# A change to a kernel

A Trainium2 kernel in raw Bass. Each change is traced through the code before it is run; then its result is given, and at the end why.

## The inputs

The reference program's inputs, by name, type and shape:

~~~text
L0_attn_x: float32 [2, 1024, 512]
L0_attn_Wq: float32 [512, 512]
L0_attn_Wk: float32 [128, 512]
L0_attn_Wv: float32 [128, 512]
L0_attn_memory: float32 [128, 128]
L0_attn_memory_norm: float32 [128, 1]
L0_attn_memory_weight: float32 [1]
L0_ffn_gate_w: float32 [512, 8]
L0_ffn_w0: float32 [8, 512, 1024]
L0_ffn_w1: float32 [8, 512, 1024]
L0_ffn_wo: float32 [8, 1024, 512]
L0_ffn_decoder_segment_ids: int32 [4, 512]
L0_ffn_decoder_positions: int32 [4, 512]
L0_c: float32 [2, 512]
L0_wmod: float32 [512, 3072]
~~~

## The kernel

This version passes the check below. Parts that the changes do not touch are left out, as marked.

~~~python
from contextlib import ExitStack
import concourse.bass as bass
from concourse import mybir
F32 = mybir.dt.float32
BF16 = mybir.dt.bfloat16
F32R = mybir.dt.float32r
I32 = mybir.dt.int32
ALU = mybir.AluOpType
ACT = mybir.ActivationFunctionType
AX = mybir.AxisListType.X
P = 128
BATCH, SEQ, D = 2, 1024, 512
TILES = BATCH * SEQ // P
TPB = SEQ // P
KD = D // P
NQ, NH, DH = 4, 8, 16
KV = NH * DH
GROUPS = BATCH * NH
# ... lines 19 to 21 left out
CHUNK = 512
STEPS = (SEQ // CHUNK) * TPB
EXPERTS, HIDDEN = 8, 1024
KH = HIDDEN // P
SLOT_TILES = 2 * TILES + EXPERTS - 1
EPS = 1e-5
# ... lines 28 to 34 left out
    def done(self, instruction):
        instruction.then_inc(self.semaphore, 1)
        self.count += 1
    def sync(self):
        self.engine.wait_ge(self.semaphore, self.base + self.count)
class Core:
    def __init__(self, nc, stack):
        self.nc, self.stack = nc, stack
        self.psum = stack.enter_context(nc.psum_tensor("psum", [P, 8, 512], F32))
    def sb(self, name, shape, dtype=F32):
        return self.stack.enter_context(self.nc.sbuf_tensor(name, shape, dtype))
    def place_arena(self):
        self.base = -(-self.nc.sbuf_base // 64) * 64
        self.arena = self.place("arena", 0, [ARENA])
    def place(self, name, word, shape, dtype=F32):
        return self.nc.alloc_sbuf_tensor_at(name, [P] + shape, dtype, offset=self.base + 4 * word)
    def sem(self, name):
        return self.stack.enter_context(self.nc.semaphore(name))
    def at(self, word, shape, dtype=F32):
        n = 1
        for s in shape:
            n *= s
        words = n if dtype is not BF16 else n // 2
        assert word + words <= ARENA
        view = self.arena[:, word:word + words]
        if dtype is not F32:
            view = view.bitcast(dtype)
        if len(shape) > 1:
            names = "abcd"[:len(shape)]
            view = view.rearrange(f"p ({' '.join(names)}) -> p {' '.join(names)}",
                                  **dict(zip(names[1:], shape[1:])))
        return view
ARENA = 35072
AT_PARTS = 5120 + 2 * NQ * CHUNK
AT_KV = 16384
AT_Q = AT_KV + TILES * 2 * KV
AT_STAGE = AT_Q + TILES * D
AT_MOD = ARENA
AT_X = AT_MOD + BATCH * 6 * D
AT_GATE_ATT = AT_X + TILES * D
MATRIX = KD * HIDDEN
CUT = 2 * MATRIX + MATRIX // 2
AT_WO = 2 * 2 * CUT
# ... lines 78 to 84 stand in the diff
    w_high = core.place("wqkv_high", 3 * KD * D, [KD, WIDTH], F32R)
    hT = core.place("hT_parts", AT_STAGE + 1024, [2, 2, KD, P], F32R)
    LOW, HIGH = 0, 1
# ... lines 88 to 101 stand in the diff
    ps_eluT = core.psum[:, 3, :]
    ps_mem = core.psum[:, 4:6, :].rearrange("p b (g n) -> p (b g) n", g=2)
    ps_mod = core.psum[:, 6:8, :]
    c_loaded, mw_loaded, consts_loaded, wqkv_loaded, memn_loaded = (
        core.sem(n) for n in ("c_loaded", "mw_loaded", "consts_loaded", "wqkv_loaded", "memn_loaded"))
    x_loaded = [core.sem(f"x_loaded{b}") for b in range(BATCH)]
    wmod_loaded = [core.sem(f"wmod_loaded{n}") for n in range(3)]
    wmod_b_loaded = core.sem("wmod_b_loaded")
    exp_c, exp_mw, silu_ready, mod_psum, mod_stored, mod_signed = (
        core.sem(n) for n in ("exp_c", "exp_mw", "silu_ready", "mod_psum", "mod_stored", "mod_signed"))
    var_ready, std_ready, h_ready, hT_psum, high_ready, low_ready, q_psum, kv_psum, q_stored, kv_stored = (
        core.sem(n) for n in ("var_ready", "std_ready", "h_ready", "hT_psum", "h_high_ready", "h_low_ready", "q_psum",
                              "kv_psum", "q_stored", "kv_stored"))
    min_ready, exp_ready, elu_ready, eluT_psum, eluT_ready, mem_psum, mem_used = (
        core.sem(n) for n in ("min_ready", "exp_ready", "elu_ready", "eluT_psum", "eluT_ready",
                              "mem_psum", "mem_used"))
# ... lines 118 to 124 stand in the diff
            sp.dma_start(m.c_cols[:, :], dram.c).then_inc(c_loaded, 16)
            sp.dma_start(m.mw[:, 0:1], dram.mw.partition_broadcast(P)).then_inc(mw_loaded, 16)
            sp.dma_start(m.consts[:, :], dram.consts).then_inc(consts_loaded, 16)
            xs = dram.x.rearrange("(i p) d -> p i d", p=P)
            wm = dram.wmod.rearrange("(k p) (n d) -> n p k d", p=P, n=6)
            sp.dma_start(wmod[:, SCALE_A], wm[SCALE_A]).then_inc(wmod_loaded[SCALE_A], 16)
# ... lines 131 to 143 stand in the diff
            sp.wait_ge(slots_zeroed, 16)
# ... lines 145 to 154 stand in the diff
            pool.drain()
            nc.gpsimd.tensor_scalar(sign, sign, -1.0, None, ALU.add)
            pool.drain()
            nc.gpsimd.tensor_tensor(g, g, sign, ALU.mult)
            pool.drain()
            nc.gpsimd.tensor_scalar(g, g, 0.25, None, ALU.max)
            pool.drain()
            nc.gpsimd.tensor_tensor(m.gate_b[:, :, :], g, sign, ALU.mult)
            pool.drain()
        @block.scalar
        def _(act):
            act.wait_ge(c_loaded, 16)
            nc.scalar.activation(m.c_exp[:, :], m.c_cols[:, :], ACT.Exp, scale=-1.0).then_inc(exp_c, 1)
            act.wait_ge(mw_loaded, 16)
            nc.scalar.activation(m.mw[:, 1:2], m.mw[:, 0:1], ACT.Exp, scale=-1.0).then_inc(exp_mw, 1)
            act.wait_ge(consts_loaded, 16)
            nc.scalar.copy(m.ident16[:, :], m.ident[:, :])
            def keep_modulation(pieces):
                for n in pieces:
                    for b in range(BATCH):
                        act.wait_ge(mod_psum, 2 * n + b + 1)
# ... lines 176 to 190 stand in the diff
                nc.scalar.copy(hT[:, u, HIGH], ps_hT.rearrange("p (k s) -> p k s", k=KD)).then_inc(high_ready, 1)
            def store_tile(i):
                act.wait_ge(q_psum, i + 1)
                nc.scalar.copy(m.q[:, i, :], ps_q).then_inc(q_stored, 1)
                act.wait_ge(kv_psum, i + 1)
                nc.scalar.copy(m.kv[:, i, :], ps_kv).then_inc(kv_stored, 1)
            def elu_exp(i):
                act.wait_ge(min_ready, i + 1)
                nc.scalar.activation(q_min, q_min, ACT.Exp).then_inc(exp_ready, 1)
# ... lines 200 to 206 stand in the diff
                store_tile(i)
                elu_turned(i - 1)
            keep_modulation((2,))
            turned_tile(0, 0)
# ... lines 211 to 220 stand in the diff
            elu_turned(TILES - 2)
            elu_exp(TILES - 1)
            elu_turned(TILES - 1)
        @block.vector
        def _(dve):
            own = Chain(dve, dve_own)
            dve.wait_ge(exp_c, 1)
            own.done(nc.vector.tensor_scalar(m.c_exp[:, :], m.c_exp[:, :], 1.0, None, ALU.add))
            own.sync()
            own.done(nc.vector.reciprocal(m.c_exp[:, :], m.c_exp[:, :]))
            own.sync()
            own.done(nc.vector.tensor_tensor(m.c_exp[:, :], m.c_exp[:, :], m.c_cols[:, :], ALU.mult))
            own.sync()
            nc.vector.tensor_copy(
                silu_c, m.c_exp[:, :].rearrange("p (k b) -> p b k", b=BATCH)[:, :, :, None]
                .to_broadcast([P, BATCH, KD, P])).then_inc(silu_ready, 1)
            dve.wait_ge(exp_mw, 1)
            own.done(nc.vector.tensor_scalar(m.mw[:, 1:2], m.mw[:, 1:2], 1.0, None, ALU.add))
            own.sync()
# ... lines 240 to 258 stand in the diff
                own.done(nc.vector.tensor_scalar(mod_tmp, g, 0.0, 2.0, ALU.is_ge, ALU.mult))
                own.sync()
                own.done(nc.vector.tensor_scalar(mod_tmp, mod_tmp, -1.0, None, ALU.add))
                own.done(nc.vector.scalar_tensor_tensor(g, g, -1.0, g, ALU.mult, ALU.max))
                own.sync()
                own.done(nc.vector.scalar_tensor_tensor(g, g, 0.25, mod_tmp, ALU.max, ALU.mult))
                own.sync()
                own.done(nc.vector.tensor_scalar(m.gate_mem[:, :, :], g, m.mw[:, 2:3], None, ALU.mult))
                own.done(nc.vector.tensor_scalar(m.gate_att[:, :, :], g, m.mw[:, 3:4], None, ALU.mult))
                own.sync()
            def normalise(i, u, own):
                wait(dve, hT_psum, i - 1)
                own.done(nc.vector.scalar_tensor_tensor(
                    h_tok[u], m.x[:, i, :], m.mean[:, bass.ds(i, 1)], m.mod[:, i // TPB, SCALE_A, :],
                    ALU.subtract, ALU.mult))
                own.sync()
                nc.vector.scalar_tensor_tensor(
                    h_tok[u], h_tok[u], m.rstd[:, bass.ds(i, 1)], m.mod[:, i // TPB, SHIFT_A, :],
                    ALU.mult, ALU.add).then_inc(h_ready, 1)
            def low_part(i, u):
# ... lines 279 to 294 stand in the diff
                own.sync()
                for g in range(NQ):
                    last = nc.vector.scalar_tensor_tensor(
                        mem_out[:, g * KV:(g + 1) * KV], ps_mem[:, g, 0:KV], m.mem_den[:, g:g + 1],
                        m.gate_mem[:, i // TPB, g * KV:(g + 1) * KV], ALU.mult, ALU.mult)
                last.then_inc(mem_used, 1)
                dve.wait_ge(mem_used, i + 1)
# ... lines 302 to 324 stand in the diff
                step(2 * j + 1, 1, in_loop)
# ... lines 326 to 335 stand in the diff
        def _(pe):
            pe.wait_ge(silu_ready, 1)
            def modulate(pieces):
                for n in pieces:
                    pe.wait_ge(wmod_loaded[order[n]], 16)
                    for b in range(BATCH):
                        wait(pe, mod_stored, 2 * (n - 1) + b + 1)
                        for k in range(KD):
# ... lines 344 to 356 stand in the diff
                for k in range(KD):
                    last = nc.tensor.transpose(ps_hT[:, k * P:(k + 1) * P], h_tok[u][:, k * P:(k + 1) * P],
                                               m.ident)
                last.then_inc(hT_psum, 1)
            def project(ps, u, columns, done):
                for k in range(KD):
                    for p, (h_part, w) in enumerate(((HIGH, w_high), (HIGH, w_low), (LOW, w_high))):
                        last = nc.tensor.matmul(ps, hT[:, u, h_part, k, :], w[:, k, columns],
                                                start=k + p == 0, stop=k == KD - 1 and p == 2)
                last.then_inc(done, 1)
            def project_q(i, u):
                pe.wait_ge(low_ready, i + 1)
                wait(pe, q_stored, i)
                project(ps_q, u, slice(0, D), q_psum)
            def project_kv(i, u):
                wait(pe, kv_stored, i)
                project(ps_kv, u, slice(D, WIDTH), kv_psum)
            def turn_elu(i):
                pe.wait_ge(elu_ready, i + 1)
                wait(pe, eluT_ready, i)
                for g in range(NQ):
                    last = nc.tensor.transpose(ps_eluT[:, g * P:(g + 1) * P], elu[:, g * P:(g + 1) * P], m.ident)
                last.then_inc(eluT_psum, 1)
            def remember(i):
                pe.wait_ge(eluT_ready, i + 1)
                wait(pe, mem_used, i)
                for g in range(NQ):
                    last = nc.tensor.matmul(ps_mem[:, g, 0:KV + 1], eluT[:, g, :], memn[:, 0:KV + 1],
# ... lines 385 to 393 left out
            pe.wait_ge(consts_loaded, 16)
            turn_tile(0, 0)
            pe.wait_ge(memn_loaded, 16)
            turn_tile(1, 1)
            pe.wait_ge(w_low_ready, 1)
            project_q(0, 0)
            project_kv(0, 0)
            turn_tile(2, 0)
# ... lines 402 to 411 stand in the diff
            project_kv(TILES - 1, 1)
            turn_elu(TILES - 2)
# ... lines 414 to 429 stand in the diff
    k = m.kv[:, bass.ds(b * TPB, TPB), bass.ds(h * DH, DH)]
    qp = m.q_parts.rearrange("p t g (j d) -> p t g j d", j=PARTS)
    kp = m.k_parts.rearrange("p t (j d) -> p t j d", j=PARTS)
    nc.gpsimd.tensor_copy(qp[:, :, :, 0, :], q)
    nc.gpsimd.tensor_copy(kp[:, :, 0, :], k)
    pool.drain()
    nc.gpsimd.tensor_tensor(m.rest, q, qp[:, :, :, 0, :], ALU.subtract)
    nc.gpsimd.tensor_tensor(m.rest_k, k, kp[:, :, 0, :], ALU.subtract)
# ... lines 438 to 445 left out
    nc.gpsimd.tensor_tensor(qp[:, :, :, 5, :], m.rest, qp[:, :, :, 3, :], ALU.subtract)
    nc.gpsimd.tensor_tensor(kp[:, :, 2, :], m.rest_k, kp[:, :, 1, :], ALU.subtract)
# ... lines 448 to 450 left out
def attention_order(now, ahead, behind):
    if not now and ahead:
        events = [("turn", 0), ("turn", 1)]
        for head in range(NQ):
            if head < NQ - 1:
# ... lines 456 to 472 left out
    for k in range(STEPS):
        for n in range(NQ + 1):
            if n == NQ and (k or behind):
                events.append(("out", k - 1))
            peak(peaks_in_step.get(k, (1, 1, 1, 1, 0))[n])
            if n < NQ:
                events.append(("score", NQ * k + n))
# ... lines 480 to 484 left out
def attend(nc, core, m, dram):
    q_parts, k_parts = m.q_parts, m.k_parts
    qT = core.at(0, [2, NQ, SEQ], BF16)
    kT = core.at(4096, [2, SEQ], BF16)
    probs = [core.at(5120 + 2048 * u, [NQ, CHUNK]) for u in range(2)]
    values = core.at(12288, [TPB, 32])
# ... lines 491 to 494 left out
    peak_parts = core.at(13152, [4, SHIFT, NQ], BF16)
    shift_T = core.at(13184, [CHUNK], BF16)
    denom = core.at(13440, [4, NQ])
# ... lines 498 to 504 left out
    (in_turn_bank, out_of_turn_bank, peak_psum, peak_used, peak_found, shift_ready,
     shift_loaded, score_psum, exp_done, out_done, values_ready, out_stored, given, taken, kT_ones,
     dve_own) = (
        core.sem(n) for n in (
# ... lines 509 to 526 left out
    with nc.Block() as block:
        @block.sync
        def _(sp):
            def load_shift(n, par, c, passed):
                sp.wait_ge(out_of_turn_bank, passed)
                sp.dma_start(qT[ROWS:ROWS + SHIFT, par, :, c * CHUNK:(c + 1) * CHUNK],
                             shift_T[0:SHIFT * NQ, :]).then_inc(shift_loaded, 16)
# ... lines 534 to 543 left out
        def _(pool):
            def split(n):
                lead_in = isinstance(n, int) and n == 1
                pool.wait_ge(in_turn_bank, turns_before(n - 2) + turn_place(not lead_in, True, NQ))
                pool.wait_ge(kT_ones, 3)
                split_group(nc, pool, m, n)
            def stage_values(n):
# ... lines 551 to 553 left out
                nc.gpsimd.tensor_copy(values[:, :, 0:DH],
                                      m.kv[:, bass.ds(b * TPB, TPB), bass.ds(h * DH + KV, DH)]).then_inc(values_ready, 1)
            def find_shift(n, c, passed):
# ... lines 557 to 560 left out
                nc.gpsimd.tensor_tensor(minus_peak, no_peak, peak, ALU.subtract)
# ... lines 562 to 564 left out
                nc.gpsimd.tensor_tensor(left, whole, part[0], ALU.subtract)
# ... lines 566 to 568 left out
                nc.gpsimd.tensor_tensor(part[2], left, part[1], ALU.subtract).then_inc(shift_ready, 1)
# ... lines 570 to 578 left out
            def add_output(g, c):
# ... lines 580 to 582 left out
                tiles = bass.ds(b * TPB + 4 * c, 4)
                part, into = (v[:, tiles, :].rearrange("p t (h w) -> p t h w", h=NQ)[:, :, :, bass.ds(h * DH, DH)]
                              for v in (m.q, m.x))
                gate = m.gate_att[:, b, :].rearrange("p (h w) -> p h w", h=NQ)[:, :, bass.ds(h * DH, DH)]
                nc.gpsimd.tensor_tensor(part, part, gate[:, None].to_broadcast([P, 4, NQ, DH]), ALU.mult)
                pool.drain()
                nc.gpsimd.tensor_tensor(into, into, part, ALU.add)
# ... lines 590 to 607 left out
        def _(pe):
# ... lines 609 to 613 left out
            def turn(g, now, ahead, behind):
# ... lines 615 to 617 left out
                for what, n in attention_order(now, ahead, behind):
                    if what == "turn":
# ... lines 620 to 622 left out
                        for t in range(TPB):
# ... lines 624 to 627 left out
                    elif what == "shift":
                        into_turn_bank(before, g, takes if before == "give" else passed)
                        pe.wait_ge(shift_ready, 2 * g + (2 if n else 3))
                        for t in range(4):
                            last = nc.tensor.transpose(ps_turn16[0:SHIFT * NQ, t * P:(t + 1) * P],
# ... lines 633 to 646 left out
                    elif what == "score":
                        k, head = n // NQ, n % NQ
                        c, t = k // TPB, k % TPB
# ... lines 650 to 652 left out
                        if n % (NQ * TPB) == 0:
# ... lines 654 to 659 left out
                    elif what == "out":
                        c, t = n // TPB, n % TPB
# ... lines 662 to 665 left out
                        pe.wait_ge(exp_done, UNITS * g + NQ * (n + 1))
                        for head in range(NQ):
                            last = nc.tensor.matmul(ps_out[32 * head:32 * head + 32, :], values[:, t, :],
                                                    probs[n % 2][:, head, :], start=t == 0, stop=t == TPB - 1)
# ... lines 670 to 681 left out
        def _(act):
            def turn(g, *parts):
                passed = turns_before(g)
                par = (g + 1) % 2
                for what, n in attention_order(*parts):
                    if what == "turn":
                        if n != 1:
                            act.wait_ge(in_turn_bank, passed + 1)
                            target = kT[0:ROWS, par, :] if n == 0 else qT[0:ROWS, par, n - 1, :]
                            nc.scalar.copy(target, ps_turn16[0:ROWS, :]).then_inc(out_of_turn_bank, 1)
                        passed = passed + 1
                    elif what == "shift":
                        act.wait_ge(in_turn_bank, passed + 1)
                        wait(act, shift_loaded, 16 * (2 * g + (1 if n else 2)))
                        nc.scalar.copy(shift_T[0:SHIFT * NQ, :], ps_turn16[0:SHIFT * NQ, 0:CHUNK]).then_inc(out_of_turn_bank, 1)
                        passed = passed + 1
                    elif what == "score":
                        k, head = n // NQ, n % NQ
# ... lines 700 to 704 left out
                    elif what == "out" and n in (TPB - 1, -1):
                        act.wait_ge(out_done, STEPS * g + n + 1 + FREE)
                        wait(act, given, 2 * g + n // TPB)
                        nc.scalar.copy(out_T, ps_out).then_inc(out_stored, 1)
# ... lines 709 to 711 left out
        def _(dve):
            def turn(g, *parts):
# ... lines 714 to 716 left out
                for what, n in attention_order(*parts):
# ... lines 718 to 731 left out
                    elif what == "give":
                        dve.wait_ge(given, 2 * g + n + 1)
                        o = ps_turn.rearrange("p (t h w) -> p t h w", t=4, h=NQ)
                        own.done(nc.vector.reciprocal(denom, o[:, :, :, DH]))
# ... lines 736 to 738 left out
                        target = m.q[:, bass.ds(b * TPB + 4 * c, 4), :].rearrange(
                            "p t (h w) -> p t h w", h=NQ)[:, :, :, bass.ds(h * DH, DH)]
                        nc.vector.tensor_tensor(target, o[:, :, :, 0:DH],
                                                denom[:, :, :, None].to_broadcast([P, 4, NQ, DH]),
                                                ALU.mult).then_inc(taken, 1)
# ... lines 744 to 752 left out
def route(nc, core, m, dram):
    RING = 4
    h_tok = [core.at(AT_STAGE + 3584 + 512 * u, [D]) for u in range(RING)]
    hT = [core.at(AT_STAGE + 1024 + 512 * u, [KD, P]) for u in range(2)]
    ps_hT = [core.psum[:, n, :] for n in (0, 6)]
    ps_across = [core.psum[0:EXPERTS, n, 0:2 * P] for n in (1, 3)]
    across = [core.at(AT_STAGE + 5632 + 2 * P * u, [2 * P])[0:EXPERTS] for u in range(2)]
# ... lines 760 to 762 left out
    lg, pick1, pick2, masked, base = (core.at(AT_STAGE + 2048 + 128 * n, [TILES, EXPERTS]) for n in range(5))
    chosen = core.at(AT_STAGE + 2688, [TILES + 1, EXPERTS])
    top1, top2, slot_f, expo = (core.at(AT_STAGE + 2848 + 16 * n, [TILES]) for n in range(4))
    over = core.at(AT_STAGE + 2912, [EXPERTS, 16])
    lower = core.at(AT_STAGE + 3040, [EXPERTS, EXPERTS])
    counts, starts_f = (core.at(AT_STAGE + 3104 + 8 * n, [EXPERTS]) for n in range(2))
    tile_ge = core.at(AT_STAGE + 3120, [SLOT_TILES, EXPERTS - 1])
    tile_f = core.at(AT_STAGE + 3120 + SLOT_TILES * 7, [SLOT_TILES])
    (var_ready, std_ready, h_ready, h_kept, hT_psum, hT_ready, across_psum, across_ready, logit_psum, logit_used, diff_ready,
     exp_ready, chosen_ready, ranked, scattered, x1_kept, dve_own) = (
        core.sem(n) for n in ("var_ready_b", "std_ready_b", "h_ready_b", "h_kept", "hT_psum_b",
                              "hT_ready_b", "across_psum", "across_ready", "logit_psum", "logit_used", "diff_ready", "exp_ready_b",
                              "chosen_ready", "ranked", "scattered", "x1_kept", "dve_own_c"))
    with nc.Block() as block:
# ... lines 777 to 788 left out
                    nc.gpsimd.indirect_dma_start(
                        out=dram.slots_x,
                        out_offset=bass.IndirectOffsetOnAxis(ap=m.slots[:, j, i:i + 1], axis=0),
                        in_=m.q[:, i, :], in_offset=None).then_inc(scattered, 16)
            pool.wait_ge(scattered, 16 * 2 * TILES)
        @block.vector
        def _(dve):
            own = Chain(dve, dve_own)
# ... lines 797 to 804 stand in the diff
            own.sync()
            def normalise(j, own):
                i = RING * j
                for u in range(RING):
                    wait(dve, hT_psum, i + u - RING + 1)
                    wait(dve, h_kept, i + u - RING + 1)
                    own.done(nc.vector.scalar_tensor_tensor(
                        h_tok[u], m.x[:, i + u, :], m.mean[:, bass.ds(i + u, 1)],
                        m.mod[:, (i + u) // TPB, SCALE_B, :], ALU.subtract, ALU.mult))
# ... lines 814 to 816 left out
            def finish(j, u, own):
                i = RING * j
                dve.wait_ge(dve_own, own.base + own.count - (0 if u == RING - 1 else 1))
                nc.vector.scalar_tensor_tensor(
                    h_tok[u], h_tok[u], m.rstd[:, bass.ds(i + u, 1)], m.mod[:, (i + u) // TPB, SHIFT_B, :],
                    ALU.mult, ALU.add).then_inc(h_ready, 1)
# ... lines 823 to 834 left out
            def pick(source, best, one_hot):
# ... lines 836 to 839 left out
                own.done(nc.vector.tensor_tensor(one_hot, one_hot, m.falling[:, None, :].to_broadcast(R), ALU.mult))
# ... lines 841 to 846 left out
            own.done(nc.vector.scalar_tensor_tensor(masked, pick1, -3e38, lg, ALU.mult, ALU.add))
            own.sync()
            pick(masked, top2, pick2)
            nc.vector.tensor_tensor(expo, top2, top1, ALU.subtract).then_inc(diff_ready, 1)
            own.done(nc.vector.memset(chosen[:, TILES, :], 0.0))
            nc.vector.tensor_tensor(chosen[:, 0:TILES, :], pick1, pick2, ALU.add).then_inc(chosen_ready, 1)
            dve.wait_ge(exp_ready, 1)
            own.done(nc.vector.tensor_scalar(top1, expo, 1.0, None, ALU.add))
            own.sync()
            own.done(nc.vector.reciprocal(m.choice[:, 0, :], top1))
            own.sync()
            own.done(nc.vector.tensor_tensor(m.choice[:, 1, :], m.choice[:, 0, :], expo, ALU.mult))
# ... lines 859 to 864 left out
            own.done(nc.vector.tensor_reduce(counts, over, AX, ALU.add))
            own.sync()
            own.done(nc.vector.tensor_tensor(lower, counts[:, None, :].to_broadcast([P, EXPERTS, EXPERTS]),
                                             m.below, ALU.mult))
            own.sync()
            own.done(nc.vector.tensor_reduce(starts_f, lower, AX, ALU.add))
# ... lines 871 to 876 left out
            own.done(nc.vector.tensor_reduce(tile_f, tile_ge, AX, ALU.add))
            own.sync()
            own.done(nc.vector.tensor_copy(m.tile_expert[:, :], tile_f))
            own.done(nc.vector.tensor_scalar(starts_f, starts_f, float(P), None, ALU.mult))
            own.sync()
            own.done(nc.vector.tensor_tensor(base, ps_rank[:, 0:TILES, :], starts_f[:, None, :].to_broadcast(R), ALU.add))
            own.sync()
            for j, one_hot in enumerate((pick1, pick2)):
                own.done(nc.vector.tensor_tensor(masked, one_hot, base, ALU.mult))
                own.sync()
                own.done(nc.vector.tensor_reduce(slot_f, masked, AX, ALU.add))
# ... lines 888 to 892 left out
        def _(act):
            act.wait_ge(var_ready, 1)
            nc.scalar.activation(m.std[:, :], m.var[:, :], ACT.Sqrt).then_inc(std_ready, 1)
            def turned(i, u):
                act.wait_ge(hT_psum, i + 1)
                wait(act, across_psum, i - 1)
                nc.scalar.copy(hT[u], ps_hT[u].rearrange("p (k s) -> p k s", k=KD)).then_inc(hT_ready, 1)
            def keep(i, u):
                act.wait_ge(h_ready, i + 1)
                nc.scalar.copy(m.q[:, i, :], h_tok[u]).then_inc(h_kept, 1)
            def across_kept(n, bank):
                act.wait_ge(across_psum, 2 * n + 2)
                wait(act, logit_psum, n - 1)
                nc.scalar.copy(across[bank], ps_across[bank]).then_inc(across_ready, 1)
# ... lines 907 to 922 left out
        def _(pe):
            pe.wait_ge(m.gate_loaded, 16)
            def turn_tile(i, u):
                pe.wait_ge(h_ready, i + 1)
                wait(pe, hT_ready, i - 1)
                for k in range(KD):
                    last = nc.tensor.transpose(ps_hT[u % 2][:, k * P:(k + 1) * P], h_tok[u][:, k * P:(k + 1) * P], m.ident)
                last.then_inc(hT_psum, 1)
            def logits(i, u, n):
# ... lines 932 to 934 left out
                for k in range(KD):
                    last = nc.tensor.matmul(ps_across[u // 2][:, u % 2 * P:(u % 2 + 1) * P], m.gate[:, k, :],
                                            hT[u % 2][:, k, :], start=k == 0, stop=k == KD - 1)
# ... lines 938 to 971 left out
        at, words = piece
# ... lines 973 to 978 left out
def cut_weights(nc, pool, m, e, pieces, ready):
    for at, words in pieces:
# ... lines 981 to 984 left out
        nc.gpsimd.tensor_tensor(low, raw, high, ALU.subtract)
    pool.drain().then_inc(ready, 1)
def experts(nc, core, m, dram):
    x_rows = core.place("x_rows", AT_ROWS, [2, D])
    hidden = core.place("hidden", AT_ROWS + 2 * D, [2, CHUNK])
    y_rows = core.place("y_rows", AT_ROWS + 2048, [D])
    hiddenT = core.place("hiddenT", AT_ROWS + 2560, [4, P])
    hiddenT_parts = core.place("hiddenT_parts", AT_ROWS + 3072, [2, 4, P], F32R)
    xT = core.place("xT_parts", AT_ROWS + 4096, [2, 2, KD, P], F32R)
# ... lines 994 to 999 left out
    x_loaded = [core.sem(f"x_rows_loaded{u}") for u in range(2)]
    wo_dma = [core.sem(f"wo_dma{u}") for u in range(2)]
    y_out, first_low_ready, half_ready = (core.sem(n) for n in ("y_out", "first_low_ready", "half_ready"))
    (wo_ready, xT_psum, high_ready, low_ready, gate_psum, up_psum, silu_ready, hidden_ready, hT_psum, hT_ready,
     y_psum, y_ready) = (
        core.sem(n) for n in ("wo_ready", "xT_psum", "high_ready", "low_ready", "gate_psum", "up_psum", "silu_ready_m",
# ... lines 1006 to 1009 left out
    with nc.Block() as block:
        @block.sync
        def _(sp):
# ... lines 1013 to 1025 left out
            for e in range(2, EXPERTS):
                tiles = sp.value_load(m.starts[0:1, e - 1:e], min_val=0, max_val=SLOT_TILES)
                sp.wait_ge(up_psum, 2 * tiles + 1)
                load_weights(sp, m, dram, e, (W0, W1))
                sp.wait_ge(y_psum, tiles + 1)
# ... lines 1031 to 1040 left out
        def _(pe):
            def turn_rows(r, u, j):
                pe.wait_ge(x_loaded[u], 16 * (j + 1))
                wait(pe, low_ready, r)
                for k in range(KD):
# ... lines 1046 to 1052 left out
            def widen(r, u, c, buffer):
                wait(pe, hidden_ready, 2 * r - 1 + c)
                for ps, n, psum_sem in ((ps_gate[c], 0, gate_psum), (ps_up[c], 1, up_psum)):
                    for k in range(KD):
                        for p, (x_part, w_part) in enumerate(((HIGH, HIGH), (HIGH, LOW), (LOW, HIGH))):
                            at = w_part * CUT + (n * KD + k) * HIDDEN + c * CHUNK
                            last = nc.tensor.matmul(ps, xT[:, u, x_part, k, :],
                                                    parts[:, buffer, at:at + CHUNK],
                                                    start=k + p == 0, stop=k == KD - 1 and p == 2)
# ... lines 1062 to 1115 left out
        def _(act):
            def load_rows(r, u):
                act.dma_start(x_rows[:, u], slots_x[r]).then_inc(x_loaded[u], 16)
            def turned_rows(r, u, more=True):
                act.wait_ge(xT_psum, r + 1)
                wait(act, up_psum, 2 * (r - 1) + 1 if not isinstance(r, int) or r > 1 else 0)
                nc.scalar.copy(xT[:, u, HIGH], ps_xT.rearrange("p (k s) -> p k s", k=KD)).then_inc(high_ready, 1)
# ... lines 1123 to 1127 left out
            def turned_hidden(r, c):
# ... lines 1129 to 1131 left out
                nc.scalar.copy(target, ps_hT[c].rearrange("p (k s) -> p k s", k=4)).then_inc(hT_ready, 1)
            def store(r):
                act.wait_ge(y_psum, r + 2)
                wait(act, y_out, 16 * r)
                nc.scalar.copy(y_rows[:, :], ps_y).then_inc(y_ready, 1)
# ... lines 1137 to 1164 left out
        def _(dve):
            def low_part(r, u):
                dve.wait_ge(high_ready, r + 1)
                nc.vector.tensor_tensor(xT[:, u, LOW], ps_xT.rearrange("p (k s) -> p k s", k=KD), xT[:, u, HIGH],
                                        ALU.subtract).then_inc(low_ready, 1)
            def first_low(r):
                dve.wait_ge(hT_ready, 2 * r + 1)
                nc.vector.tensor_tensor(hiddenT_parts[:, LOW], ps_hT[0].rearrange("p (k s) -> p k s", k=4),
                                        hiddenT_parts[:, HIGH], ALU.subtract).then_inc(first_low_ready, 1)
            def widened(r):
                for c in range(2):
                    dve.wait_ge(silu_ready, 2 * r + c + 1)
                    dve.wait_ge(up_psum, 2 * r + c + 2)
                    nc.vector.tensor_tensor(hidden[:, c], hidden[:, c], ps_up[c], ALU.mult).then_inc(hidden_ready, 1)
# ... lines 1179 to 1192 left out
def combine(nc, core, m, dram):
    RING = 4
    rows = core.at(0, [RING, 2, D])
    gathered = [core.sem(f"gathered{n}") for n in range(RING)]
    scaled, combined, stored, dve_own = (core.sem(n) for n in ("scaled", "combined", "stored", "dve_own_d"))
    QUARTER = TILES // 4
    x1_loaded = [core.sem(f"x1_loaded{n}") for n in range(4)]
    out = dram.out.rearrange("(i p) d -> p i d", p=P)
    with nc.Block() as block:
        @block.gpsimd
        def _(pool):
            for i in range(TILES):
                wait(pool, combined, i - RING + 1)
                for j in range(2):
                    nc.gpsimd.indirect_dma_start(
                        out=rows[:, i % RING, j, :], out_offset=None, in_=dram.slots_y,
# ... lines 1209 to 1211 left out
        def _(act):
            for i in range(TILES):
                act.wait_ge(gathered[i % RING], 32 * (i // RING + 1))
                row = rows[:, i % RING, 0, :]
                nc.scalar.activation(row, row, ACT.Copy, scale=m.choice[:, 0, i:i + 1]).then_inc(scaled, 1)
        @block.vector
        def _(dve):
            for i in range(TILES):
                own = Chain(dve, dve_own, 2 * i)
                first, second = rows[:, i % RING, 0, :], rows[:, i % RING, 1, :]
                dve.wait_ge(scaled, i + 1)
                own.done(nc.vector.scalar_tensor_tensor(first, second, m.choice[:, 1, i:i + 1], first,
                                                        ALU.mult, ALU.add))
                own.sync()
                own.done(nc.vector.tensor_tensor(first, first, m.gate_b[:, i // TPB, :], ALU.mult))
# ... lines 1227 to 1229 left out
                nc.vector.tensor_tensor(m.x[:, i, :], m.x[:, i, :], first, ALU.add).then_inc(combined, 1)
        @block.sync
        def _(sp):
            x1 = dram.x1.rearrange("(i p) d -> p i d", p=P)
            for n in range(4):
                tiles = slice(n * QUARTER, (n + 1) * QUARTER)
                sp.dma_start(m.x[:, tiles, :], x1[:, tiles, :]).then_inc(x1_loaded[n], 16)
# ... lines 1237 to 1249 left out
def build(nc, dram):
    with ExitStack() as stack:
        core, m = Core(nc, stack), Names()
        width = 3 * P + EXPERTS + 16 + EXPERTS * EXPERTS + SLOT_TILES
        m.consts = core.sb("consts", [P, width])
        m.ident, m.before, m.ones = (m.consts[:, n * P:(n + 1) * P] for n in range(3))
        at = 3 * P
# ... lines 1257 to 1261 left out
        m.gate_b = core.sb("gate_b", [P, BATCH, D])
        m.gate = core.sb("gate", [P, KD, EXPERTS])
        m.c_cols = core.sb("c_cols", [P, KD * BATCH])
        m.c_exp = core.sb("c_exp", [P, KD * BATCH])
        m.mw = core.sb("mw", [P, 4])
        m.mem_den = core.sb("mem_den", [P, NQ])
        m.stats = core.sb("stats", [P, TILES, 6])
        m.mean, m.var, m.std, m.rstd = (core.sb(n, [P, TILES]) for n in ("mean", "var", "std", "rstd"))
# ... lines 1270 to 1273 left out
        m.gate_loaded, m.slots_ready = core.sem("gate_loaded"), core.sem("slots_ready")
        m.ready_to_turn = core.sem("ready_to_turn")
        m.w_dma = [core.sem(f"w_dma{u}") for u in range(2)]
        m.weights_ready = core.sem("weights_ready")
        core.place_arena()
        m.mod = core.place("mod", AT_MOD, [BATCH, 6, D])
        m.x = core.place("x_tokens", AT_X, [TILES, D])
        m.gate_att = core.place("gate_att", AT_GATE_ATT, [BATCH, D])
        m.w_raw = [core.place(f"w_raw{u}", 2 * u * CUT, [CUT]) for u in range(2)]
        m.w_parts = core.place("w_parts", 0, [2, 2, CUT], F32R)
        m.wo = core.place("wo_half", AT_WO, [2, KH // 2, D])
        m.q = core.at(AT_Q, [TILES, D])
        m.kv = core.at(AT_KV, [TILES, 2 * KV])
        m.q_parts = core.at(AT_PARTS, [TPB, NQ, ROWS], BF16)
        m.k_parts = core.at(AT_PARTS + 1536, [TPB, ROWS], BF16)
        m.rest = core.at(AT_PARTS + 1920, [TPB, NQ, DH])
        m.rest_k = core.at(AT_PARTS + 2432, [TPB, DH])
# ... lines 1291 to 1295 left out
def kernel(**inputs):
# ... lines 1297 to 1300 left out
    c = a["c"].T.reshape(KD, P, BATCH).transpose(1, 0, 2).reshape(P, KD * BATCH)
    memn = np.concatenate([a["attn_memory"], a["attn_memory_norm"], a["attn_memory_norm"]], 1)
    arrays = {
        "x": a["attn_x"].reshape(BATCH * SEQ, D),
        "wqkv": np.concatenate([a["attn_Wq"].T, a["attn_Wk"].T, a["attn_Wv"].T], 1),
        "memn": memn, "mw": a["attn_memory_weight"], "gate": a["ffn_gate_w"],
        "w0": a["ffn_w0"], "w1": a["ffn_w1"], "wo": a["ffn_wo"], "c": c, "wmod": a["wmod"],
        "consts": constants(),
    }
    arrays = {k: np.ascontiguousarray(v) for k, v in arrays.items()}
    nc = bacc.Bacc("TRN2", target_bir_lowering=False, num_devices=1)
    dram = Names()
    for name, v in arrays.items():
# ... lines 1314 to 1319 stand in the diff
    result = run_bass_kernel_spmd(nc, [{"in_" + k: v for k, v in arrays.items()}], core_ids=[0])
    return result.results[0]["out"].reshape(BATCH, SEQ, D)
~~~

## The check

Each version is built for the chip and then run in the instruction-level simulator with its race detector on. The run must end, and the outputs must be finite and agree with the reference within bounds. A version can fail by a data race, a semaphore race, a deadlock, NaN or inf, wrong values, a read of memory that it has not written, or a refusal by the build. The simulator fills memory that was never written with NaN and refuses most reads of bytes that still belong to an earlier tile. The race detector takes semaphore waits and drains, with what follows from them, as order. Queue order serves between TensorE's matmuls and transposes, except in the row-tile case below; on another engine it does not order a compute instruction's write after an earlier compute instruction's read, whatever the distance. It also counts as data races, when nothing orders them, two engines on one PSUM bank and 32-partition quadrant, reads included; two matmuls from different row tiles of one tiling mode into one bank and quadrant; and two Pool instructions in which different Q7 cores both read or both write the same 16 partitions, the cores being counted from each operand's start partition. A wait on an engine's compute instruction covers its earlier compute instructions. Most reads of SBUF or PSUM bytes last written under another tensor's name are refused, padding included.

## Change 1, to the kernel above

~~~diff
--- before.py
+++ after.py
@@ -78,7 +78,8 @@
 AT_ROWS = AT_WO + MATRIX
 def modulate_and_project(nc, core, m, dram):
     wmod = core.at(0, [3, KD, D])
-    wmod_b = core.at(0, [6, KD, D // 2])
+    wmod_b = core.at(0, [3, KD, D])
+    rows_b = core.place("rows_b", AT_PARTS, [D])
     WIDTH = D + 2 * KV
     wqkv = core.at(6 * KD * D, [KD, WIDTH])
     w_low = core.place("wqkv_low", 6 * KD * D, [KD, WIDTH], F32R)
@@ -88,14 +89,13 @@
     memn = core.at(AT_STAGE + 6144, [KV + 2])
     h_tok = [core.at(AT_STAGE + 512 * u, [D]) for u in range(2)]
     q_min = core.at(AT_PARTS + 2560, [D])
-    q_max = core.place("q_max", AT_GATE_ATT + BATCH * D, [D])[:, :]
     elu = core.at(AT_STAGE + 3072, [D])
     eluT = core.at(AT_STAGE + 3584, [NQ, P])
     mem_out = core.at(AT_STAGE + 4096, [D])
     m.gate_mem = core.at(AT_STAGE + 4608, [BATCH, D])
     m.zeros = core.at(AT_STAGE + 5632, [D])
     silu_c = core.at(6 * KD * D + KD * WIDTH, [BATCH, KD, P])
-    mod_tmp = core.at(AT_STAGE + 3072, [BATCH, D])
+    mod_tmp = core.at(AT_STAGE + 4096, [BATCH, D])
     ps_hT = core.psum[:, 0, :]
     ps_q = core.psum[:, 1, :]
     ps_kv = core.psum[:, 2, 0:2 * KV]
@@ -118,7 +118,8 @@
     dve_own, zeros_set, slots_zeroed, w_high_ready, w_low_ready = (
         core.sem(n) for n in ("dve_own_a", "zeros_set", "slots_zeroed", "w_high_ready", "w_low_ready"))
     order = [SCALE_A, SHIFT_A, GATE_A]
-    HALF = D // 2
+    rows_psum, rows_ready, rows_kept = (core.sem(n) for n in ("rows_psum", "rows_ready", "rows_kept"))
+    b_spread = [core.sem(f"b_spread{b}") for b in range(BATCH)]
     with nc.Block() as block:
         @block.sync
         def _(sp):
@@ -131,13 +132,19 @@
             sp.dma_start(m.x[:, 0:TPB, :], xs[:, 0:TPB, :]).then_inc(x_loaded[0], 16)
             sp.dma_start(wmod[:, SHIFT_A], wm[SHIFT_A]).then_inc(wmod_loaded[SHIFT_A], 16)
             sp.dma_start(wmod[:, GATE_A], wm[GATE_A]).then_inc(wmod_loaded[GATE_A], 16)
+            sp.dma_start(wqkv, dram.wqkv.rearrange("(k p) n -> p k n", p=P)).then_inc(wqkv_loaded, 16)
             sp.dma_start(m.x[:, TPB:TILES, :], xs[:, TPB:TILES, :]).then_inc(x_loaded[1], 16)
-            sp.dma_start(wqkv, dram.wqkv.rearrange("(k p) n -> p k n", p=P)).then_inc(wqkv_loaded, 16)
             sp.dma_start(memn, dram.memn).then_inc(memn_loaded, 16)
             sp.wait_ge(mod_psum, 2 * len(order))
-            for t in range(6):
-                sp.dma_start(wmod_b[:, t], wm[3 + t // 2][:, :, t % 2 * HALF:(t % 2 + 1) * HALF]).then_inc(wmod_b_loaded, 16)
+            for t in range(3):
+                sp.dma_start(wmod_b[:, t], wm[3 + t]).then_inc(wmod_b_loaded, 16)
             sp.dma_start(m.gate[:, :, :], dram.gate.rearrange("(k p) e -> p k e", p=P)).then_inc(m.gate_loaded, 16)
+            sp.wait_ge(rows_ready, 3)
+            for t in range(3):
+                sp.dma_start(dram.mod_b[:, t, :], rows_b[32 * t:32 * t + BATCH, :]).then_inc(rows_kept, 16)
+            sp.wait_ge(rows_kept, 3 * 16)
+            for b in range(BATCH):
+                sp.dma_start(m.mod[:, b, 3:6, :], dram.mod_b[b].partition_broadcast(P)).then_inc(b_spread[b], 16)
             sp.wait_ge(zeros_set, 1)
             sp.dma_start(dram.slots_x.rearrange("(r p) d -> p r d", p=P),
                          m.zeros[:, None, :].to_broadcast([P, SLOT_TILES, D])).then_inc(slots_zeroed, 16)
@@ -145,10 +152,12 @@
         @block.gpsimd
         def _(pool):
             nc.gpsimd.memset(m.zeros, 0.0).then_inc(zeros_set, 1)
+            pool.wait_ge(rows_kept, 3 * 16)
             pool.wait_ge(q_stored, TPB)
             pool.wait_ge(kv_stored, TPB)
             split_group(nc, pool, m, 0)
-            pool.wait_ge(mod_stored, 2 * 3 + 2 * 6)
+            for b in range(BATCH):
+                pool.wait_ge(b_spread[b], 16)
             scale, g, sign = m.mod[:, :, SCALE_B, :], m.mod[:, :, GATE_B, :], core.at(0, [BATCH, D])
             nc.gpsimd.tensor_scalar(scale, scale, 1.0, None, ALU.add)
             nc.gpsimd.tensor_scalar(sign, g, 0.0, 2.0, ALU.is_ge, ALU.mult)
@@ -176,15 +185,20 @@
                         one = 1.0 if order[n] == SCALE_A else 0.0
                         nc.scalar.activation(m.mod[:, b, order[n], :], ps_mod[:, b, :], ACT.Copy,
                                              bias=one).then_inc(mod_stored, 1)
-            def keep_half(t, b):
-                act.wait_ge(mod_psum, 6 + 2 * t + b + 1)
-                halves = m.mod[:, b].rearrange("p n (h w) -> p (n h) w", h=2)
-                nc.scalar.copy(halves[:, 6 + t, :], ps_mod[:, b, 0:HALF]).then_inc(mod_stored, 1)
-            keep_modulation((0, 1))
+            def keep_rows():
+                act.wait_ge(rows_psum, 1)
+                for t in range(3):
+                    rows = slice(32 * t, 32 * t + BATCH)
+                    nc.scalar.copy(rows_b[rows, :], ps_mod[rows, 0, :]).then_inc(rows_ready, 1)
+            def find_std(b):
+                tiles = slice(b * TPB, (b + 1) * TPB)
+                act.wait_ge(var_ready, b + 1)
+                nc.scalar.activation(m.std[:, tiles], m.var[:, tiles], ACT.Sqrt).then_inc(std_ready, 1)
+            keep_modulation((0,))
+            find_std(0)
+            keep_modulation((1,))
             act.wait_ge(wqkv_loaded, 16)
             nc.scalar.copy(w_high[:, :, :], wqkv).then_inc(w_high_ready, 1)
-            act.wait_ge(var_ready, 1)
-            nc.scalar.activation(m.std[:, :], m.var[:, :], ACT.Sqrt).then_inc(std_ready, 1)
             def turned_tile(i, u):
                 act.wait_ge(hT_psum, i + 1)
                 wait(act, kv_psum, i - 1)
@@ -200,7 +214,8 @@
             def elu_turned(i):
                 act.wait_ge(eluT_psum, i + 1)
                 wait(act, mem_psum, i)
-                nc.scalar.copy(eluT, ps_eluT.rearrange("p (k s) -> p k s", k=NQ)).then_inc(eluT_ready, 1)
+                nc.scalar.activation(eluT, ps_eluT.rearrange("p (k s) -> p k s", k=NQ), ACT.Copy,
+                                     bias=-1.0).then_inc(eluT_ready, 1)
             def step(i, u):
                 turned_tile(i + 1, 1 - u)
                 elu_exp(i - 1)
@@ -211,10 +226,11 @@
             turned_tile(1, 1)
             store_tile(0)
             step(1, 1)
+            find_std(1)
+            keep_rows()
             with act.Fori(1, TILES // 2 - 1) as j:
                 for u in range(2):
                     step(2 * j + u, u)
-                    keep_half(j - 1, u)
             step(TILES - 2, 0)
             elu_exp(TILES - 2)
             store_tile(TILES - 1)
@@ -240,19 +256,21 @@
             own.done(nc.vector.reciprocal(m.mw[:, 2:3], m.mw[:, 1:2]))
             own.sync()
             own.done(nc.vector.tensor_scalar(m.mw[:, 3:4], m.mw[:, 2:3], -1.0, 1.0, ALU.mult, ALU.add))
-            for b in range(BATCH):
+            def statistics(b):
                 dve.wait_ge(x_loaded[b], 16)
                 for i in range(b * TPB, (b + 1) * TPB):
                     own.done(nc.vector.bn_stats(m.stats[:, i, :], m.x[:, i, :]))
-            own.sync()
-            mean_and_variance(nc, own, m)
-            own.sync()
-            nc.vector.tensor_scalar(m.var[:, :], m.var[:, :], EPS, None, ALU.add).then_inc(var_ready, 1)
-            dve.wait_ge(std_ready, 1)
-            own.done(nc.vector.reciprocal(m.rstd[:, :], m.std[:, :]))
-            dve.wait_ge(w_high_ready, 1)
-            nc.vector.tensor_tensor(w_low[:, :, :], wqkv, w_high[:, :, :], ALU.subtract).then_inc(w_low_ready, 1)
-            own.sync()
+                own.sync()
+                tiles = slice(b * TPB, (b + 1) * TPB)
+                mean_and_variance(nc, own, m, tiles)
+                nc.vector.tensor_scalar(m.var[:, tiles], m.var[:, tiles], EPS, None, ALU.add).then_inc(var_ready, 1)
+            def invert(b):
+                tiles = slice(b * TPB, (b + 1) * TPB)
+                dve.wait_ge(std_ready, b + 1)
+                own.done(nc.vector.reciprocal(m.rstd[:, tiles], m.std[:, tiles]))
+                own.sync()
+            statistics(0)
+            invert(0)
             def find_gates():
                 dve.wait_ge(mod_stored, 2 * len(order))
                 g = m.mod[:, :, GATE_A, :]
@@ -279,16 +297,14 @@
                 dve.wait_ge(high_ready, i + 1)
                 nc.vector.tensor_tensor(hT[:, u, LOW], ps_hT.rearrange("p (k s) -> p k s", k=KD), hT[:, u, HIGH],
                                         ALU.subtract).then_inc(low_ready, 1)
-            def elu_parts(i, own):
+            def elu_min(i):
                 dve.wait_ge(q_stored, i + 1)
                 wait(dve, elu_ready, i)
                 nc.vector.tensor_scalar(q_min, m.q[:, i, :], 0.0, None, ALU.min).then_inc(min_ready, 1)
-                own.done(nc.vector.tensor_scalar(q_max, m.q[:, i, :], 0.0, -1.0, ALU.max, ALU.add))
-            def elu_sum(i, own):
+            def elu_sum(i):
                 dve.wait_ge(exp_ready, i + 1)
                 wait(dve, eluT_psum, i)
-                own.sync()
-                nc.vector.tensor_tensor(elu, q_max, q_min, ALU.add).then_inc(elu_ready, 1)
+                nc.vector.scalar_tensor_tensor(elu, m.q[:, i, :], 0.0, q_min, ALU.max, ALU.add).then_inc(elu_ready, 1)
             def add_memory(i, own):
                 dve.wait_ge(mem_psum, i + 1)
                 own.done(nc.vector.reciprocal(m.mem_den[:, :], ps_mem[:, :, KV]))
@@ -302,23 +318,27 @@
                 own.done(nc.vector.tensor_tensor(m.x[:, i, :], m.x[:, i, :], mem_out, ALU.add))
                 own.sync()
             def step(i, u, own):
-                elu_parts(i - 1, own)
+                elu_min(i - 1)
                 normalise(i + 2, u, own)
                 low_part(i + 1, 1 - u)
-                elu_sum(i - 1, own)
+                elu_sum(i - 1)
                 add_memory(i - 2, own)
             dve.wait_ge(mod_stored, 4)
             normalise(0, 0, own)
             normalise(1, 1, own)
+            dve.wait_ge(w_high_ready, 1)
+            nc.vector.tensor_tensor(w_low[:, :, :], wqkv, w_high[:, :, :], ALU.subtract).then_inc(w_low_ready, 1)
             low_part(0, 0)
             normalise(2, 0, own)
             low_part(1, 1)
-            find_gates()
-            elu_parts(0, own)
+            elu_min(0)
             normalise(3, 1, own)
             low_part(2, 0)
-            elu_sum(0, own)
-            per_step = 4
+            elu_sum(0)
+            find_gates()
+            statistics(1)
+            invert(1)
+            per_step = 3
             with dve.Fori(1, TILES // 2 - 1) as j:
                 in_loop = Chain(dve, dve_own, own.count + (j - 1) * (2 * per_step))
                 step(2 * j, 0, in_loop)
@@ -326,10 +346,10 @@
                 assert in_loop.count == 2 * per_step
             own.count += (TILES - 4) * per_step
             for i in range(TILES - 2, TILES + 1):
-                elu_parts(i - 1, own)
+                elu_min(i - 1)
                 if i == TILES - 2:
                     low_part(TILES - 1, 1)
-                elu_sum(i - 1, own)
+                elu_sum(i - 1)
                 add_memory(i - 2, own)
             add_memory(TILES - 1, own)
         @block.tensor
@@ -344,13 +364,14 @@
                             last = nc.tensor.matmul(ps_mod[:, b, :], silu_c[:, b, k, :],
                                                     wmod[:, order[n], k, :], start=k == 0, stop=k == KD - 1)
                         last.then_inc(mod_psum, 1)
-            def modulate_half(t, b):
-                pe.wait_ge(wmod_b_loaded, 6 * 16)
-                pe.wait_ge(mod_stored, 6 + 2 * (t - 1) + b + 1)
+            def modulate_rows():
+                pe.wait_ge(wmod_b_loaded, 3 * 16)
+                pe.wait_ge(mod_stored, 2 * len(order))
                 for k in range(KD):
-                    last = nc.tensor.matmul(ps_mod[:, b, 0:HALF], silu_c[:, b, k, :], wmod_b[:, t, k, :],
-                                            start=k == 0, stop=k == KD - 1)
-                last.then_inc(mod_psum, 1)
+                    for t in range(3):
+                        last = nc.tensor.matmul(ps_mod[32 * t:32 * t + BATCH, 0, :], m.c_exp[:, BATCH * k:BATCH * (k + 1)],
+                                                wmod_b[:, t, k, :], start=k == 0, stop=k == KD - 1)
+                last.then_inc(rows_psum, 1)
             def turn_tile(i, u):
                 pe.wait_ge(h_ready, i + 1)
                 wait(pe, low_ready, i)
@@ -402,10 +423,10 @@
             project_q(1, 1)
             project_kv(1, 1)
             turn_elu(0)
+            modulate_rows()
             with pe.Fori(1, TILES // 2 - 1) as j:
                 for u in range(2):
                     step(2 * j + u, u)
-                    modulate_half(j - 1, u)
             step(TILES - 2, 0)
             project_q(TILES - 1, 1)
             remember(TILES - 3)
@@ -414,16 +435,18 @@
             remember(TILES - 2)
             turn_elu(TILES - 1)
             remember(TILES - 1)
-def mean_and_variance(nc, own, m):
-    even, odd = m.stats[:, :, 1], m.stats[:, :, 4]
-    own.done(nc.vector.tensor_tensor(m.mean[:, :], even, odd, ALU.add))
-    own.done(nc.vector.tensor_tensor(m.var[:, :], even, odd, ALU.subtract))
-    own.done(nc.vector.tensor_tensor(m.std[:, :], m.stats[:, :, 2], m.stats[:, :, 5], ALU.add))
+def mean_and_variance(nc, own, m, tiles):
+    even, odd = m.stats[:, tiles, 1], m.stats[:, tiles, 4]
+    mean, var, spread = m.mean[:, tiles], m.var[:, tiles], m.std[:, tiles]
+    own.done(nc.vector.tensor_tensor(mean, even, odd, ALU.add))
+    own.done(nc.vector.tensor_tensor(var, even, odd, ALU.subtract))
+    own.done(nc.vector.tensor_tensor(spread, m.stats[:, tiles, 2], m.stats[:, tiles, 5], ALU.add))
     own.sync()
-    own.done(nc.vector.tensor_scalar(m.mean[:, :], m.mean[:, :], 0.5, None, ALU.mult))
-    own.done(nc.vector.scalar_tensor_tensor(m.var[:, :], m.var[:, :], 0.25, m.var[:, :], ALU.mult, ALU.mult))
+    own.done(nc.vector.tensor_scalar(mean, mean, 0.5, None, ALU.mult))
+    own.done(nc.vector.scalar_tensor_tensor(var, var, 0.25, var, ALU.mult, ALU.mult))
     own.sync()
-    own.done(nc.vector.scalar_tensor_tensor(m.var[:, :], m.std[:, :], 1.0 / D, m.var[:, :], ALU.mult, ALU.add))
+    own.done(nc.vector.scalar_tensor_tensor(var, spread, 1.0 / D, var, ALU.mult, ALU.add))
+    own.sync()
 def split_group(nc, pool, m, n):
     b, h = n // NH, n % NH
     q = m.q[:, bass.ds(b * TPB, TPB), :].rearrange("p t (g w) -> p t g w", g=NQ)[:, :, :, bass.ds(h * DH, DH)]
@@ -797,8 +820,7 @@
             for i in range(TILES):
                 own.done(nc.vector.bn_stats(m.stats[:, i, :], m.x[:, i, :]))
             own.sync()
-            mean_and_variance(nc, own, m)
-            own.sync()
+            mean_and_variance(nc, own, m, slice(0, TILES))
             nc.vector.tensor_scalar(m.var[:, :], m.var[:, :], EPS, None, ALU.add).then_inc(var_ready, 1)
             dve.wait_ge(std_ready, 1)
             own.done(nc.vector.reciprocal(m.rstd[:, :], m.std[:, :]))
@@ -1314,6 +1336,7 @@
         dram.__dict__[name] = nc.dram_tensor("in_" + name, v.shape, F32, kind="ExternalInput").ap()
     dram.slots_x = nc.dram_tensor("slots_x", (SLOT_TILES * P, D), F32, kind="Internal").ap()
     dram.slots_y = nc.dram_tensor("slots_y", (SLOT_TILES * P, D), F32, kind="Internal").ap()
+    dram.mod_b = nc.dram_tensor("mod_b", (BATCH, 3, D), F32, kind="Internal").ap()
     dram.x1 = nc.dram_tensor("x1", (BATCH * SEQ, D), F32, kind="Internal").ap()
     dram.out = nc.dram_tensor("out", (BATCH * SEQ, D), F32, kind="ExternalOutput").ap()
     build(nc, dram)
~~~

### Trace

1. Hunks in order.
 - `wmod_b` becomes `[3, KD, D]` at word 0. New `rows_b` is placed at `AT_PARTS`.
 - `q_max` goes. `mod_tmp` moves to `AT_STAGE + 4096`.
 - New semaphores: `rows_psum`, `rows_ready`, `rows_kept`, `b_spread`.
 - SP: the wqkv load moves before the second x load. There are three `wmod_b` loads, then `rows_b` to `dram.mod_b`, then a broadcast into `m.mod[:, b, 3:6, :]`.
 - Pool: waits on `rows_kept` and `b_spread`.
 - ACT: `keep_rows`, `find_std(b)`, and a bias of -1 in the `eluT` copy.
 - DVE: `statistics(b)`, `invert(b)`, `elu_min`, a one-instruction `elu_sum`, `find_gates` later, `per_step = 3`.
 - PE: `modulate_rows` replaces `modulate_half`; bank 6.
 - `mean_and_variance` takes `tiles` and ends with a sync; `route` adapts. `dram.mod_b` is new.

2. Addresses in words. `wmod_b` is 3*4*512 = 6144 words, 0 to 6144. `w_high` is 6144 to 9216. AT_PARTS = 5120 + 4096 = 9216, so `rows_b` is 9216 to 9728. `q_min` is 11776 to 12288, and `wqkv` starts at 12288. In this block `rows_b` therefore meets only `q_parts` (9216 to 10752), which Pool writes in `split_group`. Pool first runs `pool.wait_ge(rows_kept, 3 * 16)`, the full count of three DMAs that read `rows_b`. The Trainium skill's DMA page says that only the full count means all data landed. `q_parts` is then written under the arena name, after the last `rows_b` access. Closed.

3. `mod_tmp` is now AT_STAGE+4096 to 5120. Does it damage `mem_out` (4096 to 4608) or `gate_mem` (4608 to 5632)? In `find_gates` the last read of `mod_tmp` is `scalar_tensor_tensor(g, g, 0.25, mod_tmp, ...)`, followed by `own.sync()`, and only then is `gate_mem` written. `mem_out` is first written by `add_memory(0)`, in the first loop step, after `find_gates` ends in a sync. The old place, 3072, would now have met a live `elu`, since `find_gates` follows `elu_sum(0)`; the new place does not. Closed.

4. `wmod_b` load over `wmod`: SP waits for `mod_psum` at 6. The only remaining increments are the six of `modulate`, so all reads of `wmod` are done. Three loads give 48, and PE waits for `3 * 16`. The contents are `wm[3 + t]` whole.

5. `modulate_rows` operands. The stationary operand is `m.c_exp[:, 2k:2k+2]`, [128, 2], F32. The columns are ordered (k b), since c is built by `reshape(KD, P, BATCH).transpose(1, 0, 2)`, so the slice is k's two batches. Does it hold silu by then? DVE multiplies `c_exp` by `c_cols`, syncs, then copies to `silu_c` with `silu_ready`, on which PE waits at its start. Nothing printed writes `c_exp` later. Moving: [128, 512] F32, one bank of output.

6. Accumulation: k outer, t inner, three groups open at once in bank 6. Does a `start` of t=1 clear t=0's bits? The outputs start at partitions 0, 32 and 64, three quadrants. The skill's PSUM page says a first matmul clears the bank times the quadrants it writes, and that groups in different quadrants are independent. All use K=128, so these are column tiles, not row tiles, as in `ps_out[32 * head:32 * head + 32, :]`. Closed.

7. Bank 6 ordering. Before: PE waits for `mod_stored` at 6, the six ACT copies, so the old reads are finished. After: the increment is on the last matmul (k=3, t=2), which covers the earlier ones. `keep_rows` waits for `rows_psum` at 1 and reads just the written partitions 0-1, 32-33 and 64-65. In this block nothing else writes banks 6 and 7; `ps_mem` is 4:6. Closed.

8. The DRAM trip. ACT writes `rows_b[rows, :]` three times, `rows_ready` reaches 3, and SP waits for 3. The DMAs read the same partitions under the same name: [2, 512] into `mod_b[:, t, :]`. After `rows_kept` 48 the reads `mod_b[b]`, [3, 512], broadcast to [128, 3, 512], match `m.mod[:, b, 3:6, :]`. Row t is modulation 3+t, as `halves[6 + t]` was. Each `b_spread[b]` has one DMA. Pool waits on both before its in-place work, and `sign` at word 0 follows PE's reads of `wmod_b` through that chain.

9. ACT's order and deadlock. `keep_modulation((0,))`, then `find_std(0)` waits for `var_ready` 1, from DVE's `statistics(0)`, which needs only `x_loaded[0]`. Then piece 1, the wqkv copy, piece 2 and the tiles. PE's piece 2 waits at most for `mod_stored` 4, which ACT reaches without PE's later work. Lines 385 to 393 are left out, but unchanged.

10. DVE: `normalise(0)`, `normalise(1)`, then `w_low` after `w_high_ready`, then `low_part(0)`, `normalise(2)`, `low_part(1)`, `elu_min(0)`, `normalise(3)`, `low_part(2)`, `elu_sum(0)`. ACT's `step(1, 1)` is `turned_tile(2)`, `elu_exp(0)`, `store_tile(1)`, `elu_turned(0)`. PE's `turn_elu(0)` needs `elu_ready` 1, given before `find_gates`. Then ACT's `find_std(1)` waits for `var_ready` 2 from `statistics(1)`, and DVE's `invert(1)` waits for `std_ready` 2. `keep_rows` needs PE's `modulate_rows`, whose needs (48 and 6) are met by SP and by earlier ACT work. No cycle. SP's new wait for `rows_ready` stands after every load that PE needs, memn included. Only `slots_x` zeroing is delayed.

11. Statistics. `normalise` reaches tile 8 in `step(6)`, while `statistics(1)` and `invert(1)` precede the loop; tiles 0 to 3 need only half 0. Within `mean_and_variance`, `spread` is the `m.std` slice; ACT overwrites it after `var_ready`, whose instruction follows the sync on the last read of `spread`. The slices of the two halves do not overlap. Closed.

12. The elu path. `elu_min(i)` writes `q_min` after `elu_ready` i, so `elu_sum(i-1)` has read it. `elu_sum(i)` waits for `exp_ready` i+1 and for `eluT_psum` i, so PE has read the old `elu`. It computes max(q, 0) + exp(min(q, 0)); the transpose is copied with bias -1, which restores elu. A Copy with a float bias already appears in `keep_modulation`. The removed `own.sync()` served `q_max` alone.

13. Chain counts. A step does one in `normalise` and two in `add_memory` (reciprocal and the x add): 3, two steps 6, as asserted. The loop runs j = 1 to 6, 36 counts, and (16-4)*3 = 36. In `route` the sync only moves inside the function; the count is unchanged.

14. Riskiest is `rows_b` under `q_parts`, closed by `pool.wait_ge(rows_kept, 3 * 16)`; next the interleaved groups in bank 6, closed by their separate quadrants. What remains is builder acceptance of the two-column column tiles and of the two-dimensional broadcast, against which no line speaks. The forecast is a pass.

Verdict before the run: it passes the check (chance of passing: 88 in 100).

### Result

The version passed the check.

## Why change 1 passed

A near version failed with a data race:

~~~text
RaceCondition: Single-core race (core 0)
WRITE(arena_49) without proper synchronization with prior op WRITE(arena_49) which is DVE instruction #37, but this WRITE is only synchronized with DVE instructions through #34.
Prior Instruction I-339 : DVE TensorScalarPtr wait:S[exp_ready]>=1 out=[dt.float32@arena_49_set+31744:[[35072, 128], [1, 512]]] in=[dt.float32@arena_49_set+20480:[[35072, 128], [1, 512]], 0, dt.float32@arena_49_set+11776:[[35072, 128], [1, 512]]] op0=AluOpType.max reverse0=False op1=AluOpType.add reverse1=False apply_transpose=False is_tensor_scalar_addr=False is_scalar_tensor_tensor=True is_tensor_tensor_scan=False negate_second_output=False  update:S[elu_ready]++1
[cut]
~~~

From that version to this one:

~~~diff
--- before.py
+++ after.py
@@ -96,5 +96,5 @@
     m.zeros = core.at(AT_STAGE + 5632, [D])
     silu_c = core.at(6 * KD * D + KD * WIDTH, [BATCH, KD, P])
-    mod_tmp = core.at(AT_STAGE + 3072, [BATCH, D])
+    mod_tmp = core.at(AT_STAGE + 4096, [BATCH, D])
     ps_hT = core.psum[:, 0, :]
     ps_q = core.psum[:, 1, :]
~~~

The change moves `find_gates()` from before `elu_min(0)` to after `elu_sum(0)`, so its scratch `mod_tmp` is written while `elu` is live. The line that keeps this right is `mod_tmp = core.at(AT_STAGE + 4096, [BATCH, D])`.

AT_STAGE is 28672, so `mod_tmp` spans words 32768 to 33792: `mem_out` and the first 512 words of `gate_mem`. `mem_out` is first written later, by `add_memory(0)`. `gate_mem` is written after the last read of `mod_tmp` and an `own.sync()`.

The near version keeps offset 3072, words 31744 to 32768, which are `elu` and `eluT`. Its message names as the prior write I-339, the `max`/`add` instruction with output at 31744 and `elu_ready` as its update: `elu_sum(0)`. That increment is not on `dve_own`, and no wait on a later DVE instruction stands between it and the first `mod_tmp` write. The later write is cut from the message; it is likely the first `mod_tmp` write, `tensor_scalar(mod_tmp, g, 0.0, 2.0, ...)`.

The deciding rule is the message's: a DVE write needs synchronization with an earlier DVE write to the same bytes. It got through #34, not #37. PE's transposes of `elu` would likely also meet that write (not run). In the kernel before the change, `find_gates()` stood ahead of the first `elu` write, which protected offset 3072.

The trace in hindsight. The forecast was right. Step 3 decided it: it noted that the old place "would now have met a live `elu`", which is where the near version's run failed, and it closed the new place with the sync before `gate_mem`.

No step that the verdict rests on proved false. One aside in step 8 was wrong: the old `halves[6 + t]` held one half of modulation `3 + t // 2`, not modulation 3+t; the new rows are still as the step says. Recounted: `rows_b` 9216 to 9728, `elu` at 31744, 3 counts a step, 36 over the loop, tile 8 normalised in `step(6)`.

Step 9 leaned partly on left-out lines of PE's `step` and the start of its sequence. Step 14 left open whether the build accepts the two-column stationary operands and the broadcast of `mod_b[b]`; the pass settles both for the build and the simulator, not for the chip.

To carry over. When a routine is moved later on its engine, recompute the word range of its scratch and check which buffers have become live there by then. An earlier write whose increment goes to another semaphore is not covered by the engine's own chain until a later instruction of that chain has been waited for.
